# A change to a kernel

A Trainium2 kernel in raw Bass. Each change is traced through the code before it is run; then its result is given, and at the end why.

## The inputs

The reference program's inputs, by name, type and shape:

~~~text
x: float32 [4, 1024, 256]
ctx_1024: float32 [4, 77, 256]
mask_BxS2_bf1: bool [4, 77]
g_xattn: float32 [1]
g_ffn: float32 [1]
L0_xattn_wq_w: float32 [256, 256]
L0_xattn_wq_b: float32 [256]
L0_xattn_wk_w: float32 [256, 256]
L0_xattn_wk_b: float32 [256]
L0_xattn_wv_w: float32 [256, 256]
L0_xattn_wv_b: float32 [256]
L0_xattn_wo_w: float32 [256, 256]
L0_xattn_wo_b: float32 [256]
L0_ffn_wf: float32 [256, 256]
L0_ffn_uf: float32 [256, 256]
L0_ffn_bf: float32 [256]
L0_ffn_wi: float32 [256, 256]
L0_ffn_ui: float32 [256, 256]
L0_ffn_bi: float32 [256]
L0_ffn_wc: float32 [256, 256]
L0_ffn_uc: float32 [256, 256]
L0_ffn_bc: float32 [256]
L0_ffn_wo: float32 [256, 256]
L0_ffn_uo: float32 [256, 256]
L0_ffn_bo: float32 [256]
L0_ffn_in_c: float32 [256]
~~~

## The kernel

This version passes the check below. Parts that the changes do not touch are left out, as marked.

~~~python
from contextlib import ExitStack
import concourse.bass as bass
from concourse import mybir
ALU = mybir.AluOpType
ACT = mybir.ActivationFunctionType
AX = mybir.AxisListType
F32 = mybir.dt.float32
F32R = mybir.dt.float32r
BF16 = mybir.dt.bfloat16
U8 = mybir.dt.uint8
P = 128
B, N, D, H, DH, NK, TOPK = 4, 1024, 256, 16, 16, 77, 64
KD = D // P
T = B * N // P
IT = T // 2
IB = N // (2 * P)
HK = H * NK
DROP = NK - TOPK
HB = 6
HC = P // DH
KC = (HK + P - 1) // P
VW = 3 * (DH + 1)
BIG = 2.0 ** 126
EPS = 1e-5
def chunk_heads(c):
    first = c * P // NK
    return first, (min((c + 1) * P, HK) - 1) // NK - first + 1
def rows(c):
    return min(P, HK - c * P)
def at_least(eng, sem, n, most=None):
    if isinstance(n, int):
        if most is not None:
            n = min(n, most)
        if n <= 0:
            return
    eng.wait_ge(sem, n)
def hold(eng, held, sem, n, most=None):
    if isinstance(n, int):
        at_least(eng, sem, n, most)
        return
    eng.wait_ge(sem, n)
    eng.sem_inc(held, 1)
def pipeline(eng, slot, start, last, begin, end):
    for i in range(start, last):
        for u in range(2):
            slot(i, u)
def own_banks(k):
    return isinstance(k, int) and k == IT - 2
def slot_is(i, n):
    return isinstance(i, int) and i == n
FIRST_HEADS = 12
PART = (2, 2, 0, 1)
SHARE = (4, 3, 1, 1)
def there(t, n=T):
    return not isinstance(t, int) or 0 <= t < n
FIRST, LAST = -3, IT + 1
BEGIN, END = IT + 1, IT + 1
def build(nc, x, ctxT, mask, w_attn, w_ffn, cols, brows, gates, out):
    x_rows = x.rearrange("b n d -> (b n) d")
    out_rows = out.rearrange("b n d -> (b n) d")
    with ExitStack() as stack:
        def sb(name, shape, dt=F32):
            return stack.enter_context(nc.sbuf_tensor(name, shape, dt))
        def ps(name, shape, dt=F32):
            return stack.enter_context(nc.psum_tensor(name, shape, dt))
        def sem(name):
            return stack.enter_context(nc.semaphore(name))
# ... lines 68 to 71 left out
        state_l = sb("state_l", [P, 3, KD, 2 * P], F32R)
        kbd = sb("kbd", [P, B, KD, HC, NK])
        vbd = sb("vbd", [P, B, KC, VW])
        wa = sb("wa", [P, 2, KD, D])
        wfh, wfl = sb("wfh", [P, 8, KD, D], F32R), sb("wfl", [P, 8, KD, D], F32R)
        col = sb("col", [P, 7, KD])
        half = sb("half", [P, 7, KD])
        kbias = sb("kbias", [P, KD])
        brow = sb("brow", [P, 3, D])
        gcol = sb("gcol", [P, 2])
        tg = sb("tg", [P, 2])
# ... lines 83 to 93 left out
        xT = sb("xT", [P, KD, 2, P])
        qT = sb("qT", [P, KD, 2, P])
        neg = sb("neg", [P, 2, H, NK])
        kept = sb("kept", [P, 2, H, NK])
# ... lines 98 to 114 left out
        o += KC * H
        cmask = stage[:, o:o + HC]
        o += HC
        ctx_in = stage[:, o:o + KD * B * NK].rearrange("p (k n) -> p k n", k=KD)
        o += KD * B * NK
# ... lines 120 to 123 left out
        keysT = keysT.rearrange("p (m b n) -> p m b n", m=KD, b=B)
        vals = probT[0:NK, 1, 0:8, :].rearrange("p c n -> p (c n)").rearrange("p (b d) -> p b d", b=B)
        ustate = neg[:].rearrange("p u h n -> p (u h n)")[:, 0:IB * 2 * D]
        ustate = ustate.rearrange("p (j u d) -> p j u d", j=IB, u=2)
        s_ps = ps("s_ps", [P, 3, 512])
        pt_ps = [ps(f"pt_ps{n}", [P, 512]) for n in range(2)]
        c_ps = ps("c_ps", [P, 512])
        o_ps = ps("o_ps", [P, 512])
        g_ps = ps("g_ps", [P, 512])
        w_in, ctx_come, wqo_come, ffn_come = sem("w_in"), sem("ctx_come"), sem("wqo_come"), sem("ffn_come")
        x_in, held = sem("x_in"), sem("held")
        row_set = sem("row_set")
        pool_set, dve_set, act_set = sem("pool_set"), sem("dve_set"), sem("act_set")
        keys_ps, keys_sb, kbd_set = sem("keys_ps"), sem("keys_sb"), sem("kbd_set")
        vals_ps, vals_sb = sem("vals_ps"), sem("vals_sb")
        vrow_ps, vrow_sb = sem("vrow_ps"), sem("vrow_sb")
        ln1_stat, ln1_var, ln1_eps, rstd1 = sem("ln1_stat"), sem("ln1_var"), sem("ln1_eps"), sem("rstd1")
# ... lines 141 to 145 left out
        score_ps, raw_in, neg_in = sem("score_ps"), sem("raw_in"), sem("neg_in")
        min_in, top1_in, left_in, top2_in, top2_cut, kept_in = (
            sem("min_in"), sem("top1_in"), sem("left_in"), sem("top2_in"), sem("top2_cut"), sem("kept_in"))
        mag_in = sem("mag_in")
        probT_ps, probT_in, ctx_ps, rden_in, ctxn_in = (
            sem("probT_ps"), sem("probT_in"), sem("ctx_ps"), sem("rden_in"), sem("ctxn_in"))
        ctxT_ps, ctxT_in, attn_ps, biased, x2_in = (
            sem("ctxT_ps"), sem("ctxT_in"), sem("attn_ps"), sem("biased"), sem("x2_in"))
        yhat_in, yT_ps, yT_in, yTl_in = sem("yhat_in"), sem("yT_ps"), sem("yT_in"), sem("yTl_in")
        f_in, i_in = sem("f_in"), sem("i_in")
        wfh_in, wfl_in, state_h_in, state_l_in = (
            sem("wfh_in"), sem("wfl_in"), sem("state_h_in"), sem("state_l_in"))
        gate_ps, gate_done, old_part, input_part, state_in = (
            sem("gate_ps"), sem("gate_done"), sem("old_part"), sem("input_part"), sem("state_in"))
        u_ps, u_in, sum_in, last_sum_in, h_in, fin_in, stored = (
            sem("u_ps"), sem("u_in"), sem("sum_in"), sem("last_sum_in"), sem("h_in"), sem("fin_in"),
            sem("stored"))
        setup_banks = (o_ps, g_ps, c_ps)
        def gate_bank(k, g):
            if own_banks(k):
                return s_ps[:, g]
            if isinstance(k, int) and k == IT - 1:
                return (g_ps[:], pt_ps[1][:], s_ps[:, 0])[g]
            return g_ps[:]
        def state_bank(j):
            return (g_ps[:], o_ps[:], s_ps[:, 2], s_ps[:, 1])[j]
        block = stack.enter_context(nc.Block())
        @block.sync
        def _(sp):
            sp.dma_start(ctx_in, ctxT.rearrange("(k p) n -> p k n", p=P)).then_inc(ctx_come, 16)
            sp.dma_start(wkv, w_attn[0:2].rearrange("a (k p) n -> p a k n", p=P)).then_inc(ctx_come, 16)
            sp.dma_start(col[:], cols.rearrange("p (a k) -> p a k", k=KD)).then_inc(w_in, 16)
            sp.dma_start(gcol[:], gates).then_inc(w_in, 16)
            def load(i):
                sp.dma_start(xres[:, bass.ds(2 * i, 2), :],
                             x_rows[bass.ds(2 * P * i, 2 * P), :].rearrange("(u p) d -> p u d", p=P)
                             ).then_inc(x_in, 16)
            load(0)
            sp.dma_start(mask8, mask.rearrange("p (b n) -> p b n", b=B)).then_inc(w_in, 16)
            sp.dma_start(brow[:], brows).then_inc(w_in, 16)
            sp.dma_start(wa[:], w_attn[2:4].rearrange("a (k p) n -> p a k n", p=P)).then_inc(wqo_come, 16)
            sp.wait_ge(x_in, 16)
            load(1)
            sp.dma_start(wf, w_ffn.rearrange("a (k p) n -> p a k n", p=P)).then_inc(ffn_come, 16)
            with sp.Fori(2, IT) as i:
                hold(sp, held, x_in, 16 * i)
                load(i)
            with sp.Fori(0, IB) as j:
                for b in range(B):
                    hold(sp, held, fin_in, B * j + b + 1)
                    sp.dma_start(out_rows[bass.ds(2 * P * (IB * b + j), 2 * P), :]
                                 .rearrange("(u p) d -> p u d", p=P),
                                 xres[:, bass.ds(2 * (IB * b + j), 2), :]).then_inc(stored, 16)
            sp.wait_ge(stored, 16 * IT)
        @block.gpsimd
        def _(pool):
            nc.gpsimd.memset(ident[:], 0.0).then_inc(pool_set, 1)
            nc.gpsimd.memset(cmask, 1.0).then_inc(pool_set, 1)
            nc.gpsimd.memset(hmask, 1.0).then_inc(pool_set, 1)
            nc.gpsimd.memset(minus_half[:], -0.5).then_inc(pool_set, 1)
            nc.gpsimd.memset(first_row[:], 0.0).then_inc(row_set, 1)
            pool.wait_ge(row_set, 1)
            nc.gpsimd.memset(first_row[0:1], 1.0).then_inc(row_set, 1)
            pool.wait_ge(pool_set, 4)
            nc.gpsimd.affine_select(out=ident[:], in_=ident[:], compare_op=ALU.not_equal, fill=1.0, base=0,
                                    pattern=[[-1, P]], channel_multiplier=1).then_inc(pool_set, 1)
            nc.gpsimd.affine_select(out=cmask, in_=cmask, compare_op=ALU.is_ge, fill=0.0, base=0,
                                    pattern=[[-DH, HC]], channel_multiplier=1).then_inc(pool_set, 1)
            nc.gpsimd.affine_select(out=hmask, in_=hmask, compare_op=ALU.is_ge, fill=0.0, base=0,
                                    pattern=[[P, KC], [-NK, H]], channel_multiplier=1).then_inc(pool_set, 1)
            pool.wait_ge(pool_set, 7)
            nc.gpsimd.affine_select(out=cmask, in_=cmask, compare_op=ALU.is_ge, fill=0.0, base=DH - 1,
                                    pattern=[[DH, HC]], channel_multiplier=-1).then_inc(pool_set, 1)
            nc.gpsimd.affine_select(out=hmask, in_=hmask, compare_op=ALU.is_ge, fill=0.0, base=NK - 1,
                                    pattern=[[-P, KC], [NK, H]], channel_multiplier=-1).then_inc(pool_set, 1)
            pool.wait_ge(pool_set, 9)
            for c in range(KC):
                h0, nh = chunk_heads(c)
                ones = vbd[:, :, c, :].rearrange("p b (h d) -> p b h d", d=DH + 1)[:, :, 0:nh, DH]
                nc.gpsimd.tensor_copy(ones, hmask[:, c:c + 1, h0:h0 + nh].broadcast_to([P, B, nh])
                                      ).then_inc(pool_set, 1)
            pool.wait_ge(dve_set, 6)
            def inverse_deviation(t, mv, ve, rs, nm, var_in, eps_in, rs_in, rstd, applied):
                hold(pool, held, var_in, t + 1)
                nc.gpsimd.tensor_scalar(ve[:], mv[:, 1:2], EPS, None, ALU.add).then_inc(eps_in, 1)
                at_least(pool, eps_in, t + 1)
                at_least(pool, applied, t)
                nc.gpsimd.tensor_tensor(rs[:], ve[:], minus_half[:], ALU.pow).then_inc(rs_in, 1)
                hold(pool, held, rs_in, t + 1)
                nc.gpsimd.tensor_scalar(nm[:], mv[:, 0:1], rs[:], -1.0, ALU.mult, ALU.mult).then_inc(rstd, 1)
            def slot(i, u):
# ... lines 237 to 249 left out
                if there(t + 1):
                    s, v = t + 1, 1 - u
                    at_least(pool, min_in, s + 1)
                    nc.gpsimd.tensor_tensor(neg[:, v], neg[:, v],
                                            negmin[:, v].rearrange("p (h o) -> p h o", o=1)
                                            .broadcast_to([P, H, NK]), ALU.add).then_inc(neg_in, 1)
                if there(t + 3):
                    s = t + 3
                    hold(pool, held, xhat_in, s + 1)
                    nc.gpsimd.tensor_tensor(xres[:, bass.ds(s, 1), :], xres[:, bass.ds(s, 1), :],
                                            tgbo[:].rearrange("p (o d) -> p o d", o=1), ALU.add
                                            ).then_inc(biased, 1)
                if u == 0 and there(i - 1, IT):
# ... lines 263 to 265 left out
                if u == 1 and slot_is(i, -1):
                    pool.wait_ge(keys_sb, KD)
                    for b in range(1, B):
                        for m in range(KD):
                            nc.gpsimd.tensor_tensor(kbd[:, b, m], keysT[:, m, b:b + 1, :].broadcast_to([P, HC, NK]),
                                                    cmask.rearrange("p (h o) -> p h o", o=1).broadcast_to([P, HC, NK]),
                                                    ALU.mult).then_inc(kbd_set, 1)
                if u == 1 and slot_is(i, 0):
# ... lines 274 to 277 left out
            def input_gate(k):
                hold(pool, held, gate_done, 4 * k + 2)
                nc.gpsimd.tensor_scalar(gate_in[:, 1], gate_in[:, 1], 0.5, 0.5, ALU.mult, ALU.add
                                        ).then_inc(i_in, 1)
            def new_state(k):
# ... lines 283 to 289 left out
                hold(pool, held, input_part, k + 1)
                nc.gpsimd.tensor_tensor(state[:, :, bass.ds((k % IB) * 2 * P, 2 * P)],
                                        gate_in[:, 0].rearrange("p (k n) -> p k n", k=KD),
                                        gate_in[:, 1].rearrange("p (k n) -> p k n", k=KD), ALU.add
                                        ).then_inc(state_in, 1)
            def old_part_of(k):
                hold(pool, held, gate_done, 4 * (k) + 1)
                nc.gpsimd.tensor_scalar(gate_in[:, 0], gate_in[:, 0], 0.5, 0.5, ALU.mult, ALU.add
                                        ).then_inc(f_in, 1)
                hold(pool, held, f_in, k + 1)
                nc.gpsimd.tensor_tensor(gate_in[:, 0].rearrange("p (k n) -> p k n", k=KD),
                                        gate_in[:, 0].rearrange("p (k n) -> p k n", k=KD),
                                        state[:, :, bass.ds(((k) % IB) * 2 * P, 2 * P)], ALU.mult
                                        ).then_inc(old_part, 1)
            def state_low(k):
                hold(pool, held, state_h_in, k + 1)
                nc.gpsimd.tensor_tensor(state_l[:, bass.ds(k % 2, 1)].rearrange("p o k n -> p (o k) n"),
                                        state[:, :, bass.ds((k % IB) * 2 * P, 2 * P)],
                                        state_h[:, bass.ds(k % 2, 1)].bitcast(F32)
                                        .rearrange("p o k n -> p (o k) n"), ALU.subtract
                                        ).then_inc(state_l_in, 1)
            def last_sums(j):
                pool.wait_ge(u_in, j + 1)
                pool.wait_ge(gate_done, 4 * (IB * (B - 1) + j + 1))
                for b in range(SHARE[j], B):
                    nc.gpsimd.tensor_tensor(hpre[:, IB * b + j], hpre[:, IB * b + j], ustate[:, j], ALU.add
                                            ).then_inc(last_sum_in, 1)
            pipeline(pool, slot, FIRST, LAST, BEGIN, END)
            new_state(IT - 2)
            last_sums(1)
            old_part_of(IT - 1)
            input_gate(IT - 1)
            for j in range(2, IB):
                last_sums(j)
        @block.vector
        def _(dve):
            dve.wait_ge(w_in, 64)
            nc.vector.tensor_scalar(kbias[:], col[:, 1], -0.25, None, ALU.mult).then_inc(dve_set, 1)
            nc.vector.tensor_scalar(half[:], col[:], 0.5, None, ALU.mult).then_inc(dve_set, 1)
            nc.vector.tensor_scalar(mbias[:], mask8, -BIG, BIG, ALU.mult, ALU.add).then_inc(dve_set, 1)
            nc.vector.tensor_reduce(anyk[:], mask8, AX.X, ALU.max).then_inc(dve_set, 1)
            dve.wait_ge(dve_set, 4)
            nc.vector.tensor_scalar(escale[:], anyk[:], -1.0, None, ALU.mult).then_inc(dve_set, 1)
            dve.wait_ge(act_set, 1)
            nc.vector.tensor_scalar(tgbo[:], brow[:, 1], tg[:, 0:1], None, ALU.mult).then_inc(dve_set, 1)
            def set_up_keys():
                dve.wait_ge(pool_set, 9)
                dve.wait_ge(keys_sb, KD)
                for m in range(KD):
                    nc.vector.tensor_tensor(kbd[:, 0, m], keysT[:, m, 0:1, :].broadcast_to([P, HC, NK]),
                                            cmask.rearrange("p (h o) -> p h o", o=1).broadcast_to([P, HC, NK]),
                                            ALU.mult).then_inc(kbd_set, 1)
            def set_up_state():
                dve.wait_ge(pool_set, 9)
                nc.vector.tensor_copy(sel.rearrange("k (h n) -> k h n", h=H),
                                      ident[0:NK, 0:NK].rearrange("p (o n) -> p o n", o=1)
                                      .broadcast_to([NK, H, NK])).then_inc(dve_set, 1)
                for j in range(IB):
                    nc.vector.tensor_copy(state[:, :, j * 2 * P:(j + 1) * 2 * P],
                                          col[:, 6, :].rearrange("p (k o) -> p k o", o=1)
                                          .broadcast_to([P, KD, 2 * P])).then_inc(state_in, 1)
                for b in range(0, B, 2):
                    dve.wait_ge(vals_ps, b // 2 + 1)
                    nc.vector.tensor_tensor(vals[:, b:b + 2],
                                            setup_banks[b // 2][0:NK, 0:2 * D].rearrange("p (b d) -> p b d", b=2),
                                            brow[0:NK, 0:1].broadcast_to([NK, 2, D]), ALU.add
                                            ).then_inc(vals_sb, 1)
            def set_up_values(chunks):
                for c in chunks:
                    h0, nh = chunk_heads(c)
                    dve.wait_ge(vrow_ps, c + 1)
                    v_out = vbd[0:rows(c), :, c, :].rearrange("p b (h d) -> p b h d", d=DH + 1)[:, :, 0:nh, 0:DH]
                    v_in = setup_banks[c % 3][0:rows(c), 0:B * nh * DH]
                    nc.vector.tensor_tensor(v_out, v_in.rearrange("p (b h d) -> p b h d", b=B, d=DH),
                                            hmask[0:rows(c), c:c + 1, h0:h0 + nh].rearrange("p o (h d) -> p o h d", d=1)
                                            .broadcast_to([rows(c), B, nh, DH]), ALU.mult).then_inc(vrow_sb, 1)
            def largest(top, u, heads):
                for h in heads:
                    done = nc.vector.max(top[:, h], neg[:, u, h])
                return done
            def take_out(dst, top, u, heads):
                for h in heads:
                    done = nc.vector.match_replace(dst[:, u, h], top[:, h], neg[:, u, h], -BIG)
                return done
            def slot(i, u):
                t = 2 * i + u
                if u == 0 and slot_is(i, IT):
                    state_low(0)
                if there(t):
                    hold(dve, held, neg_in, t + 1)
                    largest(top1, u, range(FIRST_HEADS))
                if there(t - 2):
                    s = t - 2
                    at_least(dve, biased, s + 1)
                    at_least(dve, attn_ps, s + 1)
                    nc.vector.scalar_tensor_tensor(xres[:, bass.ds(s, 1), :],
                                                   o_ps[:, D:2 * D].rearrange("p (o d) -> p o d", o=1),
                                                   tg[:, 0:1], xres[:, bass.ds(s, 1), :], ALU.mult, ALU.add
                                                   ).then_inc(x2_in, 1)
                if there(t):
                    largest(top1, u, range(FIRST_HEADS, H)).then_inc(top1_in, 1)
                if there(t - 2):
                    s = t - 2
                    hold(dve, held, x2_in, s + 1)
                    hold(dve, held, rstd2, s)
                    nc.vector.bn_stats(st2[:], xres[:, bass.ds(s, 1), :]).then_inc(ln2_stat, 1)
                if there(t):
                    hold(dve, held, top1_in, t + 1)
                    take_out(neg, top1, u, range(H - FIRST_HEADS))
                if there(t - 2):
                    hold(dve, held, ln2_stat, t - 1)
                    nc.vector.bn_aggr(mv2[:], st2[:]).then_inc(ln2_var, 1)
                if there(t):
                    take_out(neg, top1, u, range(H - FIRST_HEADS, H)).then_inc(left_in, 1)
                if u == 1 and slot_is(i, -1):
                    set_up_values(range(3))
                if there(t + 1):
                    s, v = t + 1, 1 - u
                    at_least(dve, raw_in, s + 1)
                    nc.vector.tensor_reduce(negmin[:, v], neg[:, v], AX.X, ALU.min, negate=True
                                            ).then_inc(min_in, 1)
                if slot_is(i, -2) and u == 1:
# ... lines 412 to 419 left out
                if u == 0 and slot_is(i, IT):
                    sums(0)
                cv = c_ps[:, 0:H * (DH + 1)].rearrange("p (h d) -> p h d", d=DH + 1)
                if there(t - 1):
                    at_least(dve, ctx_ps, t)
                    nc.vector.reciprocal(rden[:], cv[:, :, DH]).then_inc(rden_in, 1)
                if there(t + 5):
                    s = t + 5
                    hold(dve, held, x_in, 16 * (i + 3 + u))
                    hold(dve, held, rstd1, s)
                    nc.vector.bn_stats(st1[:], xres[:, bass.ds(s, 1), :]).then_inc(ln1_stat, 1)
                if there(t):
                    at_least(dve, top2_in, t + 1)
                    nc.vector.memset(top2[:, :, DROP - 8:8], -BIG).then_inc(top2_cut, 1)
                if there(t - 1):
                    s, v = t - 1, 1 - u
                    at_least(dve, ctxT_ps, s - 1)
                    at_least(dve, rden_in, s + 1)
                    nc.vector.tensor_tensor(ctxn[:, v].rearrange("p (h d) -> p h d", d=DH), cv[:, :, 0:DH],
                                            rden[:].rearrange("p (h o) -> p h o", o=1).broadcast_to([P, H, DH]),
                                            ALU.mult).then_inc(ctxn_in, 1)
                if there(t + 5):
                    hold(dve, held, ln1_stat, t + 6)
                    nc.vector.bn_aggr(mv1[:], st1[:]).then_inc(ln1_var, 1)
                if there(t):
                    at_least(dve, probT_ps, 3 * (t - 1))
# ... lines 446 to 449 left out
            def state_low(j):
                dve.wait_ge(last_h_in, j + 1)
                nc.vector.tensor_tensor(state_l[:, PART[j]], state[:, :, j * 2 * P:(j + 1) * 2 * P],
                                        state_h[:, PART[j]].bitcast(F32), ALU.subtract).then_inc(last_l_in, 1)
            def sums(j):
                dve.wait_ge(u_ps, j + 1)
                dve.wait_ge(kept_in, T)
                nc.vector.tensor_tensor(ustate[:, j], state_bank(j).rearrange("p (u d) -> p u d", u=2),
                                        brow[:, 2:3].broadcast_to([P, 2, D]), ALU.add).then_inc(u_in, 1)
                dve.wait_ge(u_in, j + 1)
                dve.wait_ge(gate_done, 4 * (IB * (B - 1) + j + 1))
                for b in range(SHARE[j]):
                    nc.vector.tensor_tensor(hpre[:, IB * b + j], hpre[:, IB * b + j], ustate[:, j], ALU.add
                                            ).then_inc(sum_in, 1)
            def finish(j):
                for b in range(B):
                    k = IB * b + j
                    dve.wait_ge(h_in, B * j + b + 1)
                    nc.vector.scalar_tensor_tensor(xres[:, 2 * k:2 * k + 2], hpre[:, k], tg[:, 1:2],
                                                   xres[:, 2 * k:2 * k + 2], ALU.mult, ALU.add
                                                   ).then_inc(fin_in, 1)
            pipeline(dve, slot, FIRST, LAST, BEGIN, END)
            state_low(1)
            dve.wait_ge(yT_in, IT)
            nc.vector.tensor_tensor(yTl[:].rearrange("p k u n -> p (k u n)"), pt_ps[0][:],
                                    yTh[:].rearrange("p k u n -> p (k u n)").bitcast(F32), ALU.subtract
                                    ).then_inc(yTl_in, 1)
# ... lines 477 to 480 left out
            dve.wait_ge(i_in, IT)
            nc.vector.tensor_tensor(gate_in[:, 1], gate_in[:, 1], gate_in[:, 2], ALU.mult).then_inc(input_part, 1)
            dve.wait_ge(old_part, IT)
            dve.wait_ge(input_part, IT)
# ... lines 485 to 493 left out
        def _(act):
# ... lines 495 to 501 left out
            def exps(i, u, groups):
                s, v, b = 2 * i + u - 1, 1 - u, i // IB if u == 1 else (i - 1) // IB
                at_least(act, ctx_ps, s - 1)
                for g in groups:
# ... lines 506 to 511 left out
                    else:
                        nc.scalar.activation(probT[:, v, 8], bank[:, 0:P], ACT.Exp,
                                             scale=escale[:, bass.ds(b, 1)])
                        nc.scalar.activation(probT[0:rows(9), v, 9], bank[0:rows(9), P:2 * P], ACT.Exp,
                                             scale=escale[0:rows(9), bass.ds(b, 1)]).then_inc(probT_in, 1)
            def gate(k, g):
                hold(act, held, gate_ps, 4 * k + g + 1)
# ... lines 519 to 531 left out
            def state_high(k):
                hold(act, held, state_in, k + 1)
                hold(act, held, gate_ps, 4 * (k - 2) + 3)
                nc.scalar.activation(state_h[:, bass.ds(k % 2, 1)].rearrange("p o k n -> p (o k) n"),
                                     state[:, :, bass.ds((k % IB) * 2 * P, 2 * P)], ACT.Copy
                                     ).then_inc(state_h_in, 1)
            def tanhs(j):
                for b in range(B):
                    if b < SHARE[j]:
                        act.wait_ge(sum_in, sum(SHARE[:j]) + b + 1)
                    else:
                        act.wait_ge(last_sum_in, B * j - sum(SHARE[:j + 1]) + b + 1)
                    nc.scalar.activation(hpre[:, IB * b + j], hpre[:, IB * b + j], ACT.Tanh).then_inc(h_in, 1)
            def slot(i, u):
                t = 2 * i + u
# ... lines 547 to 642 left out
            def last_high(j):
                act.wait_ge(state_in, IT + j + 1)
                if j == 1:
                    act.wait_ge(u_ps, 1)
                elif j == 2:
                    act.wait_ge(gate_ps, 4 * (IT - 2) + 3)
                elif j == 3:
                    act.wait_ge(last_parts, 1)
                nc.scalar.activation(state_h[:, PART[j]], state[:, :, j * 2 * P:(j + 1) * 2 * P], ACT.Copy
                                     ).then_inc(last_h_in, 1)
# ... lines 653 to 658 left out
            tanhs(1)
            act.wait_ge(state_in, IB + IT - 1)
            gate(IT - 1, 0)
            gate(IT - 1, 1)
            gate(IT - 1, 2)
            last_high(3)
            gate(IT - 1, 3)
            for j in range(2, IB):
                tanhs(j)
        @block.tensor
        def _(pe):
            mm = nc.tensor.matmul
            pe.wait_ge(ctx_come, 32)
            for m in range(KD):
                for k in range(KD):
                    last = mm(pt_ps[m][:, 0:B * NK], wkv[:, 0, k, m * P:(m + 1) * P], ctx_in[:, k],
                              start=(k == 0), stop=(k == KD - 1))
                last.then_inc(keys_ps, 1)
            for b in range(B):
                for k in range(KD):
                    last = mm(setup_banks[b // 2][0:NK, b % 2 * D:(b % 2 + 1) * D],
                              ctx_in[:, k, b * NK:(b + 1) * NK], wkv[:, 1, k, :],
                              start=(k == 0), stop=(k == KD - 1))
                if b % 2:
                    last.then_inc(vals_ps, 1)
            pe.wait_ge(keys_sb, KD)
            pe.wait_ge(pool_set, 9)
            pe.wait_ge(row_set, 2)
            def set_up_values():
                pe.wait_ge(dve_set, 7)
                pe.wait_ge(vals_sb, B // 2)
                for c in range(KC):
                    h0, nh = chunk_heads(c)
                    if c >= 3:
                        pe.wait_ge(vrow_sb, c - 2)
                    mm(setup_banks[c % 3][0:rows(c), 0:B * nh * DH], sel[:, c * P:c * P + rows(c)],
                       vals[:, :, h0 * DH:(h0 + nh) * DH], start=True, stop=True).then_inc(vrow_ps, 1)
            def transposes(s, u, groups):
                for g in groups:
                    at_least(pe, probT_in, 3 * s + (g == 2))
                    for c in range(4 * g, min(4 * g + 4, KC)):
                        last = nc.tensor.transpose(pt_ps[(u + g) % 2][0:rows(c), (c % 4) * P:(c % 4 + 1) * P],
                                                   kept[:, 1 - u].rearrange("p h n -> p (h n)")
                                                   [:, c * P:c * P + rows(c)], ident[:])
                    last.then_inc(probT_ps, 1)
            def of_state(k, g, m):
                return [(w[:, 2 * g + 1, kk, m * P:(m + 1) * P],
                         part[:, bass.ds(k % 2, 1), kk].rearrange("p o n -> p (o n)"))
                        for w, part in ((wfh, state_h), (wfh, state_l), (wfl, state_h)) for kk in range(KD)]
            def of_input(g, m, factors):
                return [(w[:, 2 * g, kk, m * P:(m + 1) * P], part[:, kk].rearrange("p u n -> p (u n)"))
                        for w, part in factors for kk in range(KD)]
            with_high, with_low = ((wfh, yTh), (wfl, yTh)), ((wfh, yTl),)
            def gate(k, g, chunks):
                for m in chunks:
                    dst = gate_bank(k, g)[:, m * 2 * P:(m + 1) * 2 * P]
                    products(dst, of_state(k, g, m) + of_input(g, m, with_high), stop=False)
                    if g == 0 and m == 0:
                        at_least(pe, yTl_in, k + 1)
                    done = products(dst, of_input(g, m, with_low), start=False)
                if chunks[-1] == KD - 1:
                    done.then_inc(gate_ps, 1)
            def products(dst, terms, start=True, stop=True, **checks):
                for n, (a, b) in enumerate(terms):
                    last = mm(dst, a, b, start=start and n == 0, stop=stop and n == len(terms) - 1, **checks)
                return last
            def turn_yhat(k):
                at_least(pe, yhat_in, 2 * k + 2)
                for uu in range(2):
                    for m in range(KD):
                        last = nc.tensor.transpose(pt_ps[0][:, m * 2 * P + uu * P:m * 2 * P + (uu + 1) * P],
                                                   yhat[:, uu, m * P:(m + 1) * P], ident[:])
                last.then_inc(yT_ps, 1)
            def out_input():
                for uu in range(2):
                    last = products(c_ps[:, uu * D:(uu + 1) * D],
                                    [(part[:, kk, uu], w[:, 6, kk, :]) for kk in range(KD)
                                     for w, part in ((wfh, yTh), (wfh, yTl), (wfl, yTh))])
                last.then_inc(gate_ps, 1)
            def out_state(j):
                pe.wait_ge(last_l_in, j + 1)
                if j == 0:
                    pe.wait_ge(gate_done, 4 * (IT - 3) + 3)
                elif j == 1:
                    pe.wait_ge(x2_in, T)
                else:
                    pe.wait_ge(gate_done, 4 * (IT - 2) + 3)
                for uu in range(2):
                    last = products(state_bank(j)[:, uu * D:(uu + 1) * D],
                                    [(part[:, PART[j], kk, uu * P:(uu + 1) * P], w[:, 7, kk, :]) for kk in range(KD)
                                     for w, part in ((wfh, state_h), (wfh, state_l), (wfl, state_h))])
                last.then_inc(u_ps, 1)
            def masks(i, v):
                at_least(pe, raw_in, 2 * i + 2 + v)
                for a in range(3):
                    n = min(HB, H - HB * a)
                    mm(s_ps[:, a, 0:n * NK], first_row[:],
                       mbias[:, bass.ds((i + 1) // IB, 1), :].broadcast_to([P, n, NK]), start=True, stop=True)
            def scores(i, v):
                at_least(pe, q_in, i + 2)
                for h0, h1 in ((0, HB), (HB, HC), (HC, 2 * HB), (2 * HB, H)):
                    m = h0 // HC
                    o = h0 % HB if h0 < 2 * HB else 0
                    last = mm(s_ps[:, h0 // HB, o * NK:(o + h1 - h0) * NK], qT[:, m, v],
                              kbd[:, bass.ds((i + 1) // IB, 1), m, h0 - m * HC:h1 - m * HC, :]
                              .rearrange("p b h n -> p (b h n)"), start=False, stop=True,
                              skip_group_check=True)
                last.then_inc(score_ps, 1)
            def slot(i, u):
                t = 2 * i + u
                k = i - 2
                if u == 0 and there(t + 1):
                    scores(i - 1, 1)
                if u == 0 and slot_is(i, IT):
                    out_state(0)
                if there(t + 3):
                    s = t + 3
                    at_least(pe, xhat_in, s + 1)
                    at_least(pe, probT_in, 3 * (t - 1), 3 * T)
                    at_least(pe, yT_in, k + u, IT)
                    at_least(pe, xT_in, s - 1)
                    for m in range(KD):
                        last = nc.tensor.transpose(pt_ps[1 - u][:, m * P:(m + 1) * P],
                                                   xhat[:, 1 - u, m * P:(m + 1) * P], ident[:])
                    last.then_inc(xT_ps, 1)
                if u == 1 and there(t + 1):
                    if slot_is(i, -1):
                        pe.wait_ge(kbd_set, KD)
                        pe.wait_ge(dve_set, 5)
                    if not (isinstance(i, int) and (i + 1) // IB == 0):
                        at_least(pe, kbd_set, KD * B)
                    masks(i, 0)
                    scores(i, 0)
                if u == 1 and slot_is(i, -1):
                    set_up_values()
                if there(t - 1):
                    at_least(pe, mag_in, t)
                    if u == 0:
                        at_least(pe, yT_in, k + 1, IT)
                    transposes(t - 1, u, (0,))
                if there(k, IT):
                    if u == 0:
                        at_least(pe, yT_in, k + 1)
                        at_least(pe, wfl_in, 8)
                        at_least(pe, state_l_in, k + 1)
                        if own_banks(k):
                            pe.wait_ge(raw_in, T)
                        else:
                            at_least(pe, gate_done, 4 * k - 1)
                        gate(k, 0, (0,))
                    else:
                        if not own_banks(k):
                            at_least(pe, gate_done, 4 * k + 1)
                        gate(k, 1, (0, 1))
                if there(t - 1):
                    at_least(pe, xT_in, t + 4, T)
                    transposes(t - 1, u, (1, 2))
                if there(t - 1):
                    s, v = t - 1, 1 - u
                    b = i // IB if u == 1 else (i - 1) // IB
                    at_least(pe, ctxn_in, s)
                    if u == 1:
                        at_least(pe, q_in, i + 2, IT)
                    else:
                        at_least(pe, gate_done, 4 * k)
                    for c in range(KC):
                        h0, nh = chunk_heads(c)
                        if c % 4 == 0:
                            at_least(pe, probT_in, 3 * s + c // 4 + 1)
                        last = mm(c_ps[:, h0 * (DH + 1):(h0 + nh) * (DH + 1)], probT[0:rows(c), v, c],
                                  vbd[0:rows(c), bass.ds(b, 1), c, 0:nh * (DH + 1)]
                                  .rearrange("p b n -> p (b n)"),
                                  start=(c == 0), stop=(c == KC - 1), skip_group_check=True)
                    last.then_inc(ctx_ps, 1)
                if there(k, IT):
                    if u == 0:
                        gate(k, 0, (1,))
                    else:
                        if not own_banks(k):
                            at_least(pe, gate_done, 4 * k + 2)
                        gate(k, 2, (0, 1))
                if there(t - 1):
                    s, v = t - 1, 1 - u
                    at_least(pe, x2_in, s)
                    at_least(pe, ctxn_in, s + 1)
                    for m in range(KD):
                        last = nc.tensor.transpose(o_ps[:, m * P:(m + 1) * P], ctxn[:, v, m * P:(m + 1) * P],
                                                   ident[:])
                    last.then_inc(ctxT_ps, 1)
                if u == 0 and there(i + 1, IT):
                    at_least(pe, xT_in, 2 * i + 4)
                    at_least(pe, ctxn_in, t, T)
                    at_least(pe, gate_done, 4 * k)
                    if slot_is(i, -1):
                        pe.wait_ge(wqo_come, 16)
                    if slot_is(i, 0):
                        pe.wait_ge(vrow_sb, KC)
                    for m in range(KD):
                        for kk in range(KD):
                            last = mm(c_ps[:, m * 2 * P:(m + 1) * 2 * P], wa[:, 0, kk, m * P:(m + 1) * P],
                                      xT[:, kk].rearrange("p u n -> p (u n)"), start=(kk == 0),
                                      stop=(kk == KD - 1))
                    last.then_inc(q_ps, 1)
                if u == 1 and there(t + 2):
                    masks(i, 1)
                if u == 1 and there(k + 1, IT) and not slot_is(i, IT):
                    at_least(pe, probT_in, 3 * t, 3 * T)
                    at_least(pe, xT_in, t + 4, T)
                    turn_yhat(k + 1)
                if there(t - 1):
                    s, v = t - 1, 1 - u
                    at_least(pe, ctxT_in, s + 1)
                    for m in range(KD):
                        last = mm(o_ps[:, D:2 * D], ctxnT[:, v, m], wa[:, 1, m, :], start=(m == 0),
                                  stop=(m == KD - 1))
                    last.then_inc(attn_ps, 1)
                if u == 1 and there(k, IT):
                    at_least(pe, ctxn_in, t, T)
                    at_least(pe, q_in, i + 2, IT)
                    out_input()
            pipeline(pe, slot, FIRST, LAST, BEGIN, END)
            last_k = IT - 1
            pe.wait_ge(probT_in, 3 * T)
            pe.wait_ge(yT_in, last_k)
            turn_yhat(last_k)
            out_state(1)
            pe.wait_ge(state_l_in, IT)
            pe.wait_ge(u_in, 1)
            for g in range(3):
                for m in range(KD):
                    done = products(gate_bank(last_k, g)[:, m * 2 * P:(m + 1) * 2 * P],
                                    of_state(last_k, g, m), start=(m == 0), stop=False,
                                    skip_group_check=True)
            done.then_inc(last_parts, 1)
            pe.wait_ge(yT_in, IT)
            for g in range(3):
# ... lines 895 to 898 left out
                for m in range(KD):
                    done = products(gate_bank(last_k, g)[:, m * 2 * P:(m + 1) * 2 * P],
                                    of_input(g, m, with_low), start=False, skip_group_check=True)
                done.then_inc(gate_ps, 1)
            out_state(2)
            pe.wait_ge(gate_done, 4 * last_k)
            out_input()
            out_state(3)
def kernel(**inputs):
# ... lines 908 to 911 left out
    def get(name):
        return _np.asarray(inputs[name])
    def tr(name):
        return get(name).T
    cols = ["L0_xattn_wq_b", "L0_xattn_wk_b", "L0_ffn_bf", "L0_ffn_bi", "L0_ffn_bc", "L0_ffn_bo", "L0_ffn_in_c"]
    arrays = {
        "x": get("x"),
        "ctxT": get("ctx_1024")[:, ::-1].transpose(2, 0, 1).reshape(256, 4 * 77),
        "mask": _np.broadcast_to(get("mask_BxS2_bf1").view(_np.uint8)[:, ::-1].reshape(1, -1), (128, 4 * 77)),
        "w_attn": _np.stack([tr(f"L0_xattn_w{n}_w") for n in "kvqo"]),
        "w_ffn": _np.stack([tr(f"L0_ffn_{m}{n}") for n in "fico" for m in "wu"]),
        "cols": _np.stack([get(n) for n in cols]).reshape(7, 2, 128).transpose(2, 0, 1).reshape(128, 14),
        "brows": _np.broadcast_to(_np.stack([get("L0_xattn_wv_b"), get("L0_xattn_wo_b"), get("L0_ffn_bo")]), (128, 3, 256)),
        "gates": _np.broadcast_to(_np.concatenate([get("g_xattn"), get("g_ffn")]), (128, 2)),
    }
    arrays = {f"{n}_dram": _np.ascontiguousarray(a) for n, a in arrays.items()}
    nc = _bacc.Bacc("TRN2", target_bir_lowering=False, num_devices=1)
    args = [nc.dram_tensor(n, a.shape, _mybir.dt.from_np(a.dtype), kind="ExternalInput").ap()
            for n, a in arrays.items()]
    out = nc.dram_tensor("out_dram", (4, 1024, 256), _mybir.dt.float32, kind="ExternalOutput").ap()
# ... lines 932 to 935 left out
~~~

## The check

Each version is built for the chip and then run in the instruction-level simulator with its race detector on. The run must end, and the outputs must be finite and agree with the reference within bounds. A version can fail by a data race, a semaphore race, a deadlock, NaN or inf, wrong values, a read of memory that it has not written, or a refusal by the build. The simulator fills memory that was never written with NaN and refuses most reads of bytes that still belong to an earlier tile.

## Change 1, to the kernel above

~~~diff
--- before.py
+++ after.py
@@ -17,6 +17,8 @@
 HK = H * NK
 DROP = NK - TOPK
 HB = 6
+SCORE_TILES = ((0, 0, 0, 4, 0, 0), (64, 0, 4, 4, 1, 0), (0, 1, 0, 2, 0, 4), (64, 1, 4, 4, 2, 0), (0, 1, 2, 2, 1, 4))
+HEAD_RUNS = ((0, 4, 0), (4, 2, 8), (6, 4, 4), (10, 2, 10), (12, 4, 12))
 HC = P // DH
 KC = (HK + P - 1) // P
 VW = 3 * (DH + 1)
@@ -183,7 +185,12 @@
             load(0)
             sp.dma_start(mask8, mask.rearrange("p (b n) -> p b n", b=B)).then_inc(w_in, 16)
             sp.dma_start(brow[:], brows).then_inc(w_in, 16)
-            sp.dma_start(wa[:], w_attn[2:4].rearrange("a (k p) n -> p a k n", p=P)).then_inc(wqo_come, 16)
+            sp.dma_start(wa[:, 0], w_attn[2].rearrange("(k p) n -> p k n", p=P)).then_inc(wqo_come, 16)
+            for at, n, first in HEAD_RUNS:
+                for h in range(at, at + n, 2):
+                    row, k = h % HC * DH, h // HC
+                    sp.dma_start(wa[row:row + 2 * DH, 1, k, :],
+                                 w_attn[3, (first + h - at) * DH:(first + h - at + 2) * DH, :]).then_inc(wqo_come, 16)
             sp.wait_ge(x_in, 16)
             load(1)
             sp.dma_start(wf, w_ffn.rearrange("a (k p) n -> p a k n", p=P)).then_inc(ffn_come, 16)
@@ -350,10 +357,13 @@
                                           .broadcast_to([P, KD, 2 * P])).then_inc(state_in, 1)
                 for b in range(0, B, 2):
                     dve.wait_ge(vals_ps, b // 2 + 1)
-                    nc.vector.tensor_tensor(vals[:, b:b + 2],
-                                            setup_banks[b // 2][0:NK, 0:2 * D].rearrange("p (b d) -> p b d", b=2),
-                                            brow[0:NK, 0:1].broadcast_to([NK, 2, D]), ALU.add
-                                            ).then_inc(vals_sb, 1)
+                    for at, n, first in HEAD_RUNS:
+                        done = nc.vector.tensor_tensor(
+                            vals[:, b:b + 2, at * DH:(at + n) * DH],
+                            setup_banks[b // 2][0:NK, 0:2 * D].rearrange("p (b d) -> p b d", b=2)
+                            [:, :, first * DH:(first + n) * DH],
+                            brow[0:NK, 0:1, first * DH:(first + n) * DH].broadcast_to([NK, 2, n * DH]), ALU.add)
+                    done.then_inc(vals_sb, 1)
             def set_up_values(chunks):
                 for c in chunks:
                     h0, nh = chunk_heads(c)
@@ -756,11 +766,9 @@
                        mbias[:, bass.ds((i + 1) // IB, 1), :].broadcast_to([P, n, NK]), start=True, stop=True)
             def scores(i, v):
                 at_least(pe, q_in, i + 2)
-                for h0, h1 in ((0, HB), (HB, HC), (HC, 2 * HB), (2 * HB, H)):
-                    m = h0 // HC
-                    o = h0 % HB if h0 < 2 * HB else 0
-                    last = mm(s_ps[:, h0 // HB, o * NK:(o + h1 - h0) * NK], qT[:, m, v],
-                              kbd[:, bass.ds((i + 1) // IB, 1), m, h0 - m * HC:h1 - m * HC, :]
+                for r0, m, h0, n, a, o in SCORE_TILES:
+                    last = mm(s_ps[:, a, o * NK:(o + n) * NK], qT[r0:r0 + P // 2, m, v],
+                              kbd[r0:r0 + P // 2, bass.ds((i + 1) // IB, 1), m, h0:h0 + n, :]
                               .rearrange("p b h n -> p (b h n)"), start=False, stop=True,
                               skip_group_check=True)
                 last.then_inc(score_ps, 1)
@@ -850,7 +858,7 @@
                     at_least(pe, ctxn_in, t, T)
                     at_least(pe, gate_done, 4 * k)
                     if slot_is(i, -1):
-                        pe.wait_ge(wqo_come, 16)
+                        pe.wait_ge(wqo_come, 16 + 16 * H // 2)
                     if slot_is(i, 0):
                         pe.wait_ge(vrow_sb, KC)
                     for m in range(KD):
~~~

### Trace

1. Diff, in order.
 - New tables SCORE_TILES (row start, half m, first head in half, count, bank, slot) and HEAD_RUNS (slot, count, source head).
 - SP: the single `wa` load becomes one load of `wa[:, 0]` plus several 32-row loads of `wa[.., 1, k, :]`, all on `wqo_come`.
 - DVE: each add into `vals` becomes five adds over column runs, with one `vals_sb` increment.
 - PE `scores`: four K=128 products become five K=64 products into the three banks of `s_ps`.
 - PE: the wait on `wqo_come` goes from 16 to `16 + 16 * H // 2`.

2. Which head lands in which slot? Bank `a` holds slots 6a to 6a+5.
 - Tile (0,0,0,4,0,0): heads 0-3 in slots 0-3.
 - (64,0,4,4,1,0): heads 4-7 in slots 6-9.
 - (0,1,0,2,0,4): heads 8, 9 in slots 4, 5.
 - (64,1,4,4,2,0): heads 12-15 in slots 12-15.
 - (0,1,2,2,1,4): heads 10, 11 in slots 10, 11.

 HEAD_RUNS gives slots 0-3 from 0, 4-5 from 8, 6-9 from 4, 10-11 from 10 and 12-15 from 12. The two tables agree on all sixteen.

3. Does K=64 drop any nonzero term? `kbd[:, b, m]` is keys times `cmask`. The two `cmask` selects keep p - 16h >= 0 and 15 + 16h - p >= 0, so head h of a half has only rows 16h to 16h+15. Heads 0-3 live in rows 0-63 and heads 4-7 in rows 64-127. Tile 5 (heads 2, 3, rows 32-63) starts at row 0, and tiles 2 and 4 (heads 4-7) start at row 64. The omitted rows are zeros, so the sums are unchanged.

4. Columns and accumulation. The largest tile has 4*77 = 308 columns. The slot-4 tiles span columns 308 to 461, and 462 fits a bank of 512. `masks` wrote n = 6, 6, 4 heads with `start=True` over all 128 partitions, so 462, 462 and 308 columns have their bits set. Every score tile has `start=False` and lands inside those columns. The Trainium skill's PSUM page says such a matmul adds where the bit is set. The moving pattern and the stationary operand both start at partition 0 or 64, which the skill permits as row positions.

5. The `vals` runs. For b = 0 and 2, slot columns at*16 to (at+n)*16 take source columns first*16 onward: 0-63 from 0, 64-95 from 128, 96-159 from 64, 160-191 from 160, 192-255 from 192. All 256 are covered once. `brow` is sliced by the same source range, so each bias follows its head. Shapes are [77, 2, 16n] on all three operands, with one PSUM input and one SBUF input on VectorE.

 Is one increment on the fifth add enough? PE waits `vals_sb, B // 2`. The Trainium skill gives VectorE a strict FIFO queue; the hazard its DVE page warns of is a following DVE read of those bytes, and no such read is here. The increment on the fifth add completes after the other four writes. Reuse of `setup_banks` is behind the same wait.

6. Downstream head order. `set_up_values` multiplies `sel` by `vals[:, :, h0*DH...]`, selecting by slot, and `hmask` is by slot. Thus `vbd`, `c_ps` and `ctxn` are all in slot order. Masks depend only on the key, and top-k is per slot. The output product contracts `ctxnT[:, v, m]` with `wa[:, 1, m, :]`, so those rows must be permuted.
 - Run (0,4,0): h = 0, 2 put source heads 0, 2 at rows 0, 32 of k=0.
 - (4,2,8): h = 4 gives row 64, source rows 128-159.
 - (6,4,4): h = 6 gives row 96, k=0, source 64-95; h = 8 gives row 0, k=1, source 96-127.
 - (10,2,10): h = 10 gives row 32, k=1, source 160-191.
 - (12,4,12): h = 12, 14 give rows 64 and 96.

 Every row of both halves is written once and matches its slot. Queries and their bias stay in the original feature order, which is what `kbd` uses.

7. `wqo_come` count. There are eight row loads and one query load: 9*16 = 144, and 16 + 16*16//2 = 144. The only printed wait asks for the total, so no partial fill by another DMA can satisfy it. It comes at i = -1, u = 0, before the first use of `wa[:, 0]`; the output product comes later on the same engine, so the `wa[:, 1]` rows are covered too. Whether an omitted line waits on this semaphore cannot be seen; every printed reader of `wa` is on PE.

8. Two row tiles into one bank: can they collide? Bank 0 gets tiles 1 and 3, both from row 0. Bank 2 gets tile 4 alone. Bank 1 gets tile 2 (rows 64-127) and tile 5 (rows 0-63), with no semaphore between. The skill's PSUM page warns that different row tiles in one bank must not be simultaneous. Issue order is 1, 2, 3, 4, 5. Tiles 1 and 2 may overlap, in banks 0 and 1. Tile 3 follows tile 1 in the same rows, and may overlap tile 2, but in bank 0. Tile 4 needs the rows of tile 2, so it follows tile 2's stream. The tensor page states that matmuls start and end in program order, so tile 5 starts after tile 4 has started, hence after tile 2 has streamed; it also waits for rows of tile 3. Tile 2's 308 columns are over before tile 5 begins, and tile 5's writes trail by the same drain. A detector that demands an explicit semaphore between row tiles would object here; that stays a residual risk.

9. Neighbours. Before tile 1 come full-array products (masks or others), which use both row halves, so neither half starts a score tile while they stream. At u = 0, `scores(i-1, 1)` comes long after `masks(i, 1)`. The increment of `score_ps` is on tile 5, the last issued; program-order completion makes it cover all five. The next masks wait on `raw_in`, as before, so readers of `s_ps` are still fenced.

10. Weighing. Permutation, counts, shapes and bits all agree. The riskiest new access is tile 5's write into bank 1 after tile 2 from another row tile; the order of SCORE_TILES, with `(64, 1, 4, 4, 2, 0)` between them, closes it. The forecast is a pass, with a bank conflict as the leading alternative.

Verdict before the run: it passes the check (chance of passing: 66 in 100).

### Result

The version failed with a data race.

~~~text
PsumBankConflict: PSUM bank conflict (core 0): PE WRITE(s_ps) and the earlier PE WRITE(s_ps) both use PSUM bank 1, partitions 0-31, and nothing orders them: the earlier instruction is PE instruction #27 and engine PE is only synchronized with PE instructions through #20. PSUM collision: two Tensor Engine matmuls from different row tiles (stationary operands at SBUF partitions 64 and 0, tiling mode 64x128) write the same PSUM bank quadrant (partitions 0-127 and 0-127) without ordering. The PE array runs different row tiles of one tiling mode concurrently; on trn2 this is NRT error 1004 (PSUM_COLLISION) at 4 or more fp32 columns per matmul and silently wrong sums at 1-2 columns.
Prior Instruction I-5475 :  PE Matmult out=[dt.float32@s_ps_set+512:[[1536, 128], [1, 308]]] in=[dt.float32@kbd_set+315700:[[4928, 64], [1, 308]], dt.float32@qT_set+32768:[[512, 64], [1, 128]]] start_tensor_calc=False stop_tensor_calc=True tile_size=(64, 128) tile_position=(64, 0) 
Current Instruction I-5478 :  PE Matmult out=[dt.float32@s_ps_set+820:[[1536, 128], [1, 154]]] in=[dt.float32@kbd_set+770:[[4928, 64], [1, 154]], dt.float32@qT_set+256:[[512, 64], [1, 128]]] start_tensor_calc=False stop_tensor_calc=True tile_size=(64, 128) tile_position=(0, 0)  update:S[score_ps]++1
~~~

## Trying a fix

Step 8 named this pair: tile 2 (PE #27, I-5475, rows 64-127) and tile 5 (I-5478, rows 0-63) write bank 1, while PE is synchronized only through #20. Program order was no cure. The repair must order tile 5 after tile 2's completion; three six-slot banks cannot separate the halves.

~~~diff
--- before.py
+++ after.py
@@ -147,4 +147,5 @@
         q_ps, q_in = sem("q_ps"), sem("q_in")
         score_ps, raw_in, neg_in = sem("score_ps"), sem("raw_in"), sem("neg_in")
+        shared_ps = sem("shared_ps")
         min_in, top1_in, left_in, top2_in, top2_cut, kept_in = (
             sem("min_in"), sem("top1_in"), sem("left_in"), sem("top2_in"), sem("top2_cut"), sem("kept_in"))
@@ -768,8 +769,12 @@
                 at_least(pe, q_in, i + 2)
                 for r0, m, h0, n, a, o in SCORE_TILES:
+                    if a == 1 and r0 == 0:
+                        at_least(pe, shared_ps, 2 * i + 3 + v)
                     last = mm(s_ps[:, a, o * NK:(o + n) * NK], qT[r0:r0 + P // 2, m, v],
                               kbd[r0:r0 + P // 2, bass.ds((i + 1) // IB, 1), m, h0:h0 + n, :]
                               .rearrange("p b h n -> p (b h n)"), start=False, stop=True,
                               skip_group_check=True)
+                    if a == 1 and r0 == P // 2:
+                        last.then_inc(shared_ps, 1)
                 last.then_inc(score_ps, 1)
             def slot(i, u):
~~~

Tile 2 increments `shared_ps` on completion and tile 5 waits for it. Calls run in order from `scores(-1, 0)`, so the count `2 * i + 3 + v` starts at 1 and rises by one each call. The next tile 2 follows that wait. Bank 1 is the only mixed bank. One more semaphore should fit. The main remaining risk is a fault after the early stop, such as the single `vals_sb` increment, which in-order VectorE completion should cover. Chance of passing: 88 in 100.

The patched version passed the check.

The run confirms that ordering tile 5 after tile 2 clears the conflict and that the other hunks pass with it, the single `vals_sb` increment included; it was not run on a chip. The wait cures the fault and keeps all five half-height products, but gives up any overlap of tiles 2 and 5. "three six-slot banks cannot separate the halves" holds only while every product stays half-height.

## Why change 1 failed

The Trainium skill's PSUM page decides the case: different row tiles may not access one bank at the same time, and software must order them. Disjoint columns do not help. Before the change, `qT[:, m, v]` made every score product full-row, so no two of them came from different row tiles. The skill measured error 1004 for such pairs at four or more columns; whether these two would overlap, with two others between, is not run.

The trace in hindsight. Step 8 went wrong. It found the exact pair, then closed it: "Tile 2's 308 columns are over before tile 5 begins". That was inferred from program-order start and end plus the claim that tiles 4 and 5 queue behind tiles on the same rows. Starts and ends in program order do not imply that one stream ends before another row tile starts; the tensor page shows row tiles starting about 4 ns apart. The PSUM page leaves this ordering to software, so treating a checker that wants explicit order as a residual risk inverted the rule. The wait on `shared_ps` in the patched version supplies that order.

Step 10 repeated the error by saying that the tuple order closes the access.

In step 9, "comes long after" also rested on distance in the issue order rather than on a wait; the message reports nothing there. The claim is also false as written: the masks ahead of `scores(i - 1, 1)` are `masks(i - 1, 1)` from the slot before, while `masks(i, 1)` is issued after it, and at i = 0 no product stands between `masks(-1, 1)` and `scores(-1, 1)`.

To carry over. When a full-row matmul is split into row tiles, list the row range of every product per PSUM bank. Two different row tiles of one tiling mode in one bank and quadrant need a wait, direct or through another engine, or an explicit drain, that puts the later product after the completion of the earlier one; products issued in between do not supply it.
